# A change to a kernel

A Trainium2 kernel in raw Bass. Each change is traced through the code before it is run; then its result is given, and at the end why.

## The inputs

The reference program's inputs, by name, type and shape:

~~~text
x: float32 [64, 64, 128]
ctx_2048: float32 [64, 64, 256]
L0_xattn_w_qkv: float32 [384, 128]
L0_xattn_w_proj: float32 [128, 128]
L0_xattn_b_proj: float32 [128]
L0_ffn_router_w: float32 [8, 128]
L0_ffn_actor_w1: float32 [50, 128]
L0_ffn_actor_b1: float32 [50]
L0_ffn_actor_w2: float32 [6, 50]
L0_ffn_actor_b2: float32 [6]
L0_ffn_gate_w: float32 [8, 336, 128]
L0_ffn_up_w: float32 [8, 336, 128]
L0_ffn_down_w: float32 [8, 128, 336]
L1_xattn_Wq: float32 [128, 1024]
L1_xattn_Wkv: float32 [256, 2048]
L1_xattn_null_kv: float32 [2, 64]
L1_xattn_Wout: float32 [1024, 128]
L1_xattn_ln_scale: float32 [128]
L1_xattn_ln_bias: float32 [128]
L1_ffn_norm_weight: float32 [128]
L1_ffn_router_w: float32 [8, 128]
L1_ffn_sw1: float32 [128, 512]
L1_ffn_sb1: float32 [512]
L1_ffn_sw2: float32 [512, 128]
L1_ffn_sb2: float32 [128]
L1_ffn_ew1: float32 [8, 128, 512]
L1_ffn_eb1: float32 [8, 512]
L1_ffn_ew2: float32 [8, 512, 128]
L1_ffn_eb2: float32 [8, 128]
~~~

## The kernel

This version passes the check below. Parts that the changes do not touch are left out, as marked.

~~~python
from contextlib import ExitStack, contextmanager
from collections import namedtuple
from itertools import product
import numpy as np
import concourse.bass as bass
from concourse import mybir
F32 = mybir.dt.float32
F32R = mybir.dt.float32r
ALU = mybir.AluOpType
ACT = mybir.ActivationFunctionType
AX = mybir.AxisListType
P = 128
B, N, C = 64, 64, 128
UNITS = B * N // P
GROUP = 4
GROUPS = UNITS // GROUP
COLS = GROUP * P
# ... lines 18 to 22 left out
BAND = FOUR * D0
E = 8
# ... lines 25 to 27 left out
REST = HIDDEN0 - WHOLE * P
MIXED_AFTER = (0, 2, 4, 5, 7)
LN_EPS = 1e-5
ROW = C + 2
REGION = B * N
TILE = 512
TILES = 2 * B * N // TILE + E - 1
# ... lines 35 to 37 left out
        parts, at = [], m * P
# ... lines 39 to 59 left out
def stage(nc, earlier):
    with ExitStack() as ctx:
        taken, held = [], ExitStack()
        ctx.taken = taken
        ctx.sem = lambda name: taken.append(held.enter_context(nc.semaphore(name))) or taken[-1]
# ... lines 65 to 70 left out
        self.nc, self.at, self.end = nc, at, at + size
# ... lines 72 to 80 left out
    for which, steps in order:
# ... lines 82 to 85 left out
        self.sem, self.per = ctx.sem(name), per
    def credit(self, eng):
        eng.sem_inc(self.sem, 2 * self.per)
    def at(self, u, j=None):
        return u * self.per + (2 * self.per + (self.per if j is None else j))
# ... lines 91 to 94 left out
        self.slot, self.slot4 = m % 2, m % 4
# ... lines 96 to 124 left out
    def scalar(act):
        act.wait_ge(asked, 1)
        act.activation(root[:, :], tmp[:, 0, :], ACT.Sqrt).then_inc(rooted, 1)
    return vector, scalar, ready
def attention0(nc, earlier, x, stats, ident, headmask, x_in, w_qkvT, w_projT, b_proj, ctx_kT, ctx_v, consts,
               rows):
    with stage(nc, earlier) as ctx:
        def sb(name, shape, dt=F32):
            return ctx.enter_context(nc.sbuf_tensor("a_" + name, shape, dt))
        def ps(name, shape):
            return ctx.enter_context(nc.psum_tensor("a_" + name, shape, F32))
# ... lines 136 to 144 left out
        xn = sb("xn", [P, 2, C])
# ... lines 146 to 166 left out
        loaded, first_stats, zeroed, y_begun = sem("loaded"), sem("first_stats"), sem("zeroed"), sem("y_begun")
        values_begun = sem("values_begun")
        blanked, filled = sem("blanked"), sem("filled")
# ... lines 170 to 172 left out
        xn_done, biased = mark("xn_done"), mark("biased")
# ... lines 174 to 211 left out
        def _(pool):
# ... lines 213 to 218 left out
            def step(at, on):
# ... lines 220 to 222 left out
                slot, slot4 = at(0).slot, at(0).slot4
# ... lines 224 to 236 left out
                for b in range(2):
                    last = pool.tensor_tensor(
# ... lines 239 to 307 left out
        def _(pe):
# ... lines 309 to 313 left out
            def scores(a):
# ... lines 315 to 318 left out
                for b, t, i in product(range(2), range(2), range(FOUR)):
                    rows = slice(i * BAND, (i + 1) * BAND)
# ... lines 321 to 398 left out
        def _(dve):
# ... lines 400 to 419 left out
            def normalise(a, b):
                dve.wait_ge(turned.sem, turned.at(a.u, b + 1))
                if b == 0:
                    dve.wait_ge(oT_ps_done.sem, oT_ps_done.at(a.u - 1))
                dve.reciprocal(recip[:, b, :], o_ps[:, :, D0]).then_inc(recip_done.sem, 1)
                dve.wait_ge(recip_done.sem, recip_done.at(a.u, b + 1))
                dve.tensor_tensor(o[:, b, :, :], o_ps[:, :, 0:D0],
                                  recip[:, b, :].unsqueeze(2).to_broadcast([P, PAIRS, D0]),
                                  ALU.mult).then_inc(o_done.sem, 1)
# ... lines 429 to 453 left out
class Tally:
    AHEAD = 8
    def __init__(self, ctx, name):
        self.sem = ctx.sem(name)
    def credit(self, eng):
        eng.sem_inc(self.sem, self.AHEAD)
    def at(self, n):
        return self.AHEAD + n
class Routing:
    def __init__(self, nc, ctx):
        def sb(name, shape, dt=F32):
            return ctx.enter_context(nc.sbuf_tensor("route_" + name, shape, dt))
        self.sums = sb("sums", [P, 2, P], F32R)
        self.before = sb("before", [P, E, E])
        self.first_row = sb("first_row", [P, E])
        self.ids = sb("ids", [P, 2, UNITS])
        self.in_group = sb("in_group", [P, E])
        self.seen = sb("seen", [P, E], F32R)
# ... lines 472 to 474 left out
class SplitWeights:
    def __init__(self, nc, ctx, tag, jobs, nth, raw=None):
        self.jobs, self.slots, self.nth = jobs, 3, nth
# ... lines 478 to 483 left out
    def source(self, i):
        rows, n = self.jobs[i][2].shape
        return self.raw[0:rows, i % self.slots, 0:n]
    def wait(self, eng, n):
        by_pool = n // self.nth
        if by_pool:
            eng.wait_ge(self.pool_split, by_pool)
        eng.wait_ge(self.dve_split, n - by_pool)
    def sync(self, sp, first, last):
        for i in range(first, last):
            if i >= self.slots:
                self.wait(sp, i - self.slots + 1)
            sp.dma_start(self.source(i), self.jobs[i][2]).then_inc(self.landed[i % self.slots], 16)
    def scalar(self, act, first, last):
        for i in range(first, last):
            act.wait_ge(self.landed[i % self.slots], 16 * (i // self.slots + 1))
            act.activation(self.jobs[i][0], self.source(i), ACT.Copy).then_inc(self.hi_made, 1)
    def rest(self, eng, first, last, is_pool):
        for i in range(first, last):
            if (i % self.nth == self.nth - 1) == is_pool:
                hi, lo, _ = self.jobs[i]
                eng.wait_ge(self.hi_made, i + 1)
                eng.tensor_tensor(lo, self.source(i), hi.bitcast(F32), ALU.subtract
                                  ).then_inc(self.pool_split if is_pool else self.dve_split, 1)
    def share(self, s, steps):
        n = len(self.jobs)
        return n * s // steps, n * (s + 1) // steps
# ... lines 511 to 514 left out
def experts(nc, earlier, x, stats, ident, a, gates):
    tag = "b_"
    S = CHUNKS
# ... lines 518 to 522 left out
    WS = 4
# ... lines 524 to 526 left out
    START = 26
    READ = S + LAG
# ... lines 529 to 541 left out
    with stage(nc, earlier) as ctx:
        def sb(name, shape, dt=F32):
            return ctx.enter_context(nc.sbuf_tensor(tag + name, shape, dt))
        def ps(name, shape):
            return ctx.enter_context(nc.psum_tensor(tag + name, shape, F32))
        def sem(name):
            return ctx.sem(tag + name)
        def tally(name):
            return Tally(ctx, tag + name)
# ... lines 551 to 553 left out
        before = sb("before", [P, E, E])
        mean, rstd, shift = sb("mean", [P, UNITS]), sb("rstd", [P, UNITS]), sb("shift", [P, UNITS])
        xn = sb("xn", [P, GROUP, C])
# ... lines 557 to 575 left out
        small = ((ab1[:, :], a["b_ab1"]), (aw2[:, :], a["b_aw2T"]), (ab2[:, :], a["b_ab2"]),
# ... lines 577 to 579 left out
        t_ps, l_ps = ps("t", [P, COLS]), ps("l", [P, COLS])
        logit_ps = l_ps[:, 0:GROUP * 2 * E].rearrange("p (u n e) -> p u n e", n=2, e=E)
        loaded, shifted = sem("loaded"), sem("shifted")
        xn_done, xT_ps_done, xhi_done, xlo_done = (tally(n) for n in ("xn", "xT_ps", "xhi", "xlo"))
        router_done, summed, max_done, soft_done = (tally(n) for n in ("router", "summed", "max", "soft"))
# ... lines 585 to 594 left out
        jobs = pieces(rw[:, 0, :], rw[:, 1, :], a[tag + "rw"])
# ... lines 596 to 604 left out
        weights = SplitWeights(nc, ctx, tag + "sw", jobs, 3)
# ... lines 606 to 611 left out
        def due(n, offset):
            g, rest = divmod(n - offset, S)
# ... lines 614 to 792 left out
        def _(dve):
# ... lines 794 to 807 left out
            first = before[:, :, :].unsqueeze(1).to_broadcast([P, GROUP, E, E])
# ... lines 809 to 902 left out
def attention1(nc, ctx, earlier, room, arena, x, stats, ident, a, route, dest_rows):
# ... lines 904 to 907 left out
    def tally(name):
        return Tally(ctx, "c_" + name)
# ... lines 910 to 928 left out
    xn = sb("xn", [P, 4, C])
# ... lines 930 to 956 left out
    t_ps = arena[:, 4:6, :].rearrange("p b (r k) -> p (b r) k", k=P)
# ... lines 958 to 963 left out
    small = ((ln_w[:, :], a["c_ln_w"]), (ln_b[:, :], a["c_ln_b"]), (nk[:, :], a["c_nk"]), (nv[:, :], a["c_nv"]))
    loaded, zeroed, shifted, negated = sem("loaded"), sem("zeroed"), sem("shifted"), sem("negated")
# ... lines 966 to 972 left out
    p0_done, exp_done, summed, added, inverted = (tally(n) for n in ("p0", "exp", "summed", "added", "inverted"))
    scaled, probT_out = tally("scaled"), tally("probT_out")
    turned = [tally(f"turned{i}") for i in range(2)]
    valued, hi_o, lo_o = tally("valued"), tally("hi_o"), tally("lo_o")
    projected, y_out, y_turned = tally("projected"), tally("y_out"), tally("y_turned")
# ... lines 978 to 982 left out
    jobs = pieces(flat(wq_hi[:, :, :]), flat(wq_lo[:, :, :]), a["c_wq"], 512)
# ... lines 984 to 992 left out
    weights = SplitWeights(nc, ctx, "c_sw", jobs, 2, work)
# ... lines 994 to 998 left out
    r_var_done, r_root_done, r_scaled = tally("r_var"), tally("r_root"), tally("r_scaled")
    multiplied, reduced, logit_done, expo_done = (tally(n) for n in ("multiplied", "reduced", "logit", "expo"))
    prob_done, compared, masked, pos_done = (tally(n) for n in ("prob", "compared", "masked", "pos"))
    pos_taken, filled, dest_done = (tally(n) for n in ("pos_taken", "filled", "dest"))
# ... lines 1003 to 1021 left out
    def sync(sp):
        def context(p):
            if p >= 2:
                sp.wait_ge(lo_c.sem, lo_c.at(2 * p - 2))
            sp.dma_start(craw[:, p % 2, :, :], a["c_ctxT"][:, :, p * PAIR:(p + 1) * PAIR]).then_inc(c_in[p % 2], 16)
        weights.sync(sp, 0, 3)
        context(0)
        for dst, src in small:
            sp.dma_start(dst, src).then_inc(loaded, 16)
        weights.sync(sp, 3, WK)
        context(1)
        weights.sync(sp, WK, len(jobs))
        for p in range(2, 4):
            context(p)
        for dst, src in tables:
            sp.dma_start(dst, src).then_inc(tables_in, 16)
        for p in range(4, UNITS // 2):
            context(p)
        yield
# ... lines 1041 to 1120 left out
    def scalar(act):
# ... lines 1122 to 1125 left out
        def normalise(w):
            if is_unit(w):
                act.wait_ge(shifted, 1)
                act.wait_ge(turned_x.sem, turned_x.at(w - 3))
                act.activation(xn[:, w % 4, :], x[:, w, :], ACT.Identity, scale=rstd[:, w:w + 1],
                               bias=shift[:, w:w + 1]).then_inc(normed.sem, 1)
# ... lines 1132 to 1174 left out
        def out_turned(w):
# ... lines 1176 to 1178 left out
            if is_unit(w) and w % 2 == 0:
                act.wait_ge(null_out, 1)
                act.wait_ge(projected.sem, projected.at(w // 2 + 1))
                act.wait_ge(y_turned.sem, y_turned.at(w // 2))
                act.activation(yT[:, :], yT_ps, ACT.Identity, bias=y_null[:, 0:1]).then_inc(y_out.sem, 1)
# ... lines 1184 to 1188 left out
        def row_root(g):
            act.wait_ge(r_var_done.sem, r_var_done.at(g + 1))
            act.wait_ge(r_scaled.sem, r_scaled.at(g))
# ... lines 1192 to 1196 left out
        def fill(g):
            act.wait_ge(r_scaled.sem, r_scaled.at(g + 1))
# ... lines 1199 to 1204 left out
            m.then_inc(filled.sem, 1)
        act.wait_ge(loaded, 16 * len(small))
# ... lines 1207 to 1231 left out
    def tensor(pe):
# ... lines 1233 to 1239 left out
        def turn_x(w):
            if is_unit(w):
# ... lines 1242 to 1244 left out
                pe.transpose(xT_ps[:, 0, :], xn[:, w % 4, :], ident[:, :]).then_inc(turned_x.sem, 1)
        def queries(u, i):
            if is_qk(u):
                p, r0 = u // 2 + 1, u % 2 * QUADS + 2 * i
                if u == -2:
                    weights.wait(pe, WQ)
# ... lines 1251 to 1258 left out
        def keys(u, i):
            if is_qk(u):
                p, r0 = u // 2 + 1, u % 2 * QUADS + 2 * i
                if u == -2:
                    weights.wait(pe, WK)
# ... lines 1264 to 1270 left out
        def values_in(u, i):
            if is_v(u):
                w = u + 1
                p, cols = w // 2, slice(w % 2 * P, (w % 2 + 1) * P)
                if u == -1:
                    weights.wait(pe, WV)
# ... lines 1277 to 1285 left out
        def scores(w):
            if is_unit(w):
# ... lines 1288 to 1291 left out
                for r in range(PAIRS):
                    for b in range(2):
                        for par in range(2):
                            rows, at = head_rows[par], w % 2 * P + b * N
# ... lines 1296 to 1298 left out
        def turn_probs(w, i):
            if is_unit(w):
                pe.wait_ge(scaled.sem, scaled.at(2 * w + i + 1))
                pe.wait_ge(probT_out.sem, probT_out.at(2 * (w - 1) + i + 1))
# ... lines 1303 to 1305 left out
        def values(w, i):
            if is_unit(w):
                pe.wait_ge(probT_out.sem, probT_out.at(2 * w + i + 1))
                pe.wait_ge(v_out.sem, v_out.at(2 * w + i + 1))
                pe.wait_ge(lo_o.sem, lo_o.at(2 * w + i))
                if i == 0:
                    pe.wait_ge(lo_x.sem, lo_x.at(min(w + 6, UNITS)))
# ... lines 1313 to 1315 left out
                else:
                    pe.wait_ge(null_out, 1)
                    pe.wait_ge(y_out.sem, y_out.at(w // 2))
# ... lines 1319 to 1325 left out
                m.then_inc(valued.sem, 1)
        def project(w):
            if w == -2:
                weights.wait(pe, len(jobs))
# ... lines 1330 to 1334 left out
            if is_unit(w) and w % 2 == 0:
# ... lines 1336 to 1342 left out
                m.then_inc(projected.sem, 1)
        def turn_out(w):
            if is_unit(w) and w % 2 == 0:
                pe.wait_ge(y_out.sem, y_out.at(w // 2 + 1))
# ... lines 1347 to 1350 left out
        def positions(g, n):
            pe.wait_ge(masked.sem, masked.at(g + 1))
            pe.wait_ge(lo_x.sem, lo_x.at(min(n + 4, UNITS)))
# ... lines 1354 to 1377 left out
    def vector(dve):
# ... lines 1379 to 1385 left out
        dve.wait_ge(loaded, 16 * len(small))
# ... lines 1387 to 1392 left out
        def values_out(u, i):
            if is_v(u):
                w = u + 1
                dve.wait_ge(v_made.sem, v_made.at(v_count(u, i)))
                dve.wait_ge(valued.sem, valued.at(2 * (w - 3) + i + 1))
                dve.tensor_tensor(v[:, w % 3, i * 512:(i + 1) * 512].rearrange("p (h d) -> p h d", d=D1),
                                  p_ps[:, i, :].rearrange("p (h d) -> p h d", d=D1),
                                  nv[:, :].unsqueeze(1).to_broadcast([P, PAIRS, D1]), ALU.subtract).then_inc(v_out.sem, 1)
# ... lines 1401 to 1418 left out
        def sums(w):
            if is_unit(w):
                dve.wait_ge(exp_done.sem, exp_done.at(w + 1))
                dve.tensor_reduce(total[:, w % 2, :, :], prob[:, w % 2, :, :, :], AX.X, ALU.add).then_inc(summed.sem, 1)
        def add_null(w):
            if is_unit(w):
                dve.wait_ge(summed.sem, summed.at(w + 1))
                dve.wait_ge(p0_done.sem, p0_done.at(w + 1))
                dve.tensor_tensor(total[:, w % 2, :, :], total[:, w % 2, :, :], p0[:, w % 2, :, :], ALU.add
                                  ).then_inc(added.sem, 1)
        def invert(w):
            if is_unit(w):
                dve.wait_ge(added.sem, added.at(w + 1))
                dve.wait_ge(scaled.sem, scaled.at(2 * (w - 2) + 2))
                dve.reciprocal(recip[:, w % 2, :, :], total[:, w % 2, :, :]).then_inc(inverted.sem, 1)
        def out_lower(w, i):
            if is_unit(w):
                r = slice(i * QUADS, (i + 1) * QUADS)
                turn = lambda t: t[:, w // 2 % 2, r, w % 2, :, :].rearrange("p r b q -> p b r q")
                dve.wait_ge(hi_o.sem, hi_o.at(2 * w + i + 1))
                dve.tensor_tensor(turn(oT_lo), o_ps, turn(oT_hi).bitcast(F32), ALU.subtract).then_inc(lo_o.sem, 1)
# ... lines 1440 to 1496 left out
        def scales(g):
# ... lines 1498 to 1500 left out
            dve.scalar_tensor_tensor(out=route.shift[:, mine], in0=r_agg[:, :, 0], scalar=-1.0, in1=route.rstd[:, mine],
                                     op0=ALU.mult, op1=ALU.mult).then_inc(r_scaled.sem, 1)
# ... lines 1503 to 1505 left out
        def logits(g):
            per_row = lambda t: t[:, g * GROUP:(g + 1) * GROUP].unsqueeze(2).to_broadcast([P, GROUP, E])
            dve.wait_ge(reduced.sem, reduced.at(GROUP * (g + 1)))
            dve.wait_ge(r_scaled.sem, r_scaled.at(g + 1))
# ... lines 1510 to 1520 left out
        def choose(g):
            ahead = ge[:, :, :, :].rearrange("p u e j -> p u (e j)")
            beats = gt[:, :, :, :].rearrange("p u e j -> p u (e j)")
            first = route.before[:, :, :].rearrange("p e j -> p (e j)").unsqueeze(1).to_broadcast([P, GROUP, E * E])
# ... lines 1525 to 1578 left out
        for n in ticks:
# ... lines 1580 to 1595 left out
            if n in split_at:
                weights.rest(dve, *split_at[n], False)
# ... lines 1598 to 1607 left out
            tops(n + 1)
            yield
    marks = dict(q_made=q_made, k_made=k_made, v_made=v_made, v_out=v_out, subbed=subbed, probT_out=probT_out, valued=valued,
                 projected=projected, lo_o=lo_o, y_read=y_read, r_scaled=r_scaled, filled=filled, pos_taken=pos_taken)
    return Programs(sync, gpsimd, scalar, tensor, vector), marks, wait_scattered, scattered
# ... lines 1613 to 1623 stand in the diff
    XN = 3
    W = 2 * CH * P
    half = W // 2
    def sem(name):
        return ctx.sem(tag + name)
    def tally(name):
        return Tally(ctx, tag + name)
    def sb(room, name, shape, dt=F32):
        return rooms[room].sb(tag + name, shape, dt)
    sw_raw = sb("projections", "sw_raw", [P, 3 * half])
    up_shared, down_shared = (sb("projections", n, [P, W], F32R) for n in ("up_shared", "down_shared"))
    xg = sb("projections", "xg", [P, 2, GROUP, ROW])
    y_out = sb("projections", "y_out", [P, 2, GROUP, C])
    x_hi, x_lo = (sb("inputs", f"x_{n}", [P, XS, COLS], F32R) for n in ("hi", "lo"))
    xn = sb("inputs", "xn", [P, XN, GROUP, C])
# ... lines 1639 to 1644 stand in the diff
    b_slot = sb("projections", "b_slot", [P, WS + 1, 2 * CH])
    norm_w, dummy = sb("projections", "norm_w", [P, 1]), sb("projections", "dummy", [P, 2, GROUP])
    tail, pad = sb("projections", "tail", [P, 4, GROUP, 2]), sb("projections", "pad", [P, GROUP])
    back = sb("projections", "back", [P, TILES, GROUP], mybir.dt.int32)
    plan = sb("spare", "plan", [1, CH * 2 - 1 + E * E + 2 * (TILES - E)])
    over = sb("spare", "over", [1, E, CH * 2 - 1])
    extra, ends = sb("spare", "extra", [1, E]), sb("spare", "ends", [1, E])
    upto = sb("spare", "upto", [1, E, E])
    past = sb("spare", "past", [1, TILES - E, E])
    which, skipped, at_row = (sb("spare", n, [1, TILES - E]) for n in ("which", "skipped", "at_row"))
    tile_row, tile_expert = (sb("spare", n, [1, TILES - E], mybir.dt.int32) for n in ("tile_row", "tile_expert"))
    z_ps, y_ps, t_ps = arena[:, 0:3, :], arena[:, 3:5, :], arena[:, 5, :]
# ... lines 1657 to 1659 left out
    tile_no = plan[:, 7 + E * E:7 + E * E + TILES - E]
    tile_base = plan[:, 7 + E * E + TILES - E:]
    small = ((norm_w[:, :], a["d_norm"]), (dummy[:, :, :], a["dummy"]), (plan[:, :], a["plan"]),
             (b_shared[:, :], a["d_b"][:, 0:2 * CH]),
             (b_tab[:, :, :].rearrange("p e c -> p (e c)"), a["d_b"][:, 2 * CH:]))
    loaded = sem("loaded")
    xn_done, xT_done, xhi_done, xlo_done = (tally(n) for n in ("xn", "xT", "xhi", "xlo"))
    z_done, h_act, h_dve, hi_done, lo_done, down_done = (tally(n) for n in ("z", "h_act", "h_dve", "hi", "lo", "down"))
    y_done, fin_done, out_done, tail_done = (tally(n) for n in ("y", "fin", "out", "tail"))
    t_step, m_step = sem("t_step"), sem("m_step")
    totalled, counted, planned = sem("totalled"), sem("counted"), sem("planned")
    xg_in = [sem(f"xg_in{s}") for s in range(2)]
# ... lines 1672 to 1703 stand in the diff
        eng.wait_ge(h_act.sem, h_act.at(n - n // CH))
        eng.wait_ge(h_dve.sem, h_dve.at(n // CH))
    def wait_read(eng, s):
        if on_dve(s % CH):
# ... lines 1708 to 1728 stand in the diff
                else:
                    if t == E:
                        sp.wait_ge(planned, 2)
                    r = sp.value_load(tile_row[0:1, t - E:t - E + 1], min_val=0, max_val=E * REGION)
# ... lines 1733 to 1740 stand in the diff
                e = sp.value_load(tile_expert[0:1, i:i + 1], min_val=0, max_val=E - 1)
                sp.wait_ge(y_done.sem, y_done.at(k + 2 - WS))
                sp.dma_start(b_slot[:, i % (WS + 1), :], b_tab[:, bass.ds(e, 1), :].rearrange("p a f -> p (a f)")
                             ).then_inc(up_in[slot], 16)
# ... lines 1745 to 1752 stand in the diff
                             ).then_inc(down_in[slot], 16)
# ... lines 1754 to 1761 stand in the diff
            sp.wait_ge(added[s], 16 * GROUP * ((TILES + 1 - s) // 2))
# ... lines 1763 to 1787 stand in the diff
        def x_part(k):
# ... lines 1789 to 1801 stand in the diff
                act.wait_ge(down_done.sem, down_done.at(CH * j + CH))
                act.wait_ge(fin_done.sem, fin_done.at(j - 1))
                act.activation(y_sb[:, j % 2, :], y_ps[:, j % 2, :], ACT.Identity,
                               bias=bias(j, CH)).then_inc(y_done.sem, 1)
            if 0 <= s < CH * JOBS and not on_dve(c):
                act.wait_ge(z_done.sem, z_done.at(s + 1))
                act.wait_ge(lo_done.sem, lo_done.at(s + 1 - HF))
                act.activation(h[:, s % HF, :], z_ps[:, s % ZS, :], ACT.Relu,
                               bias=bias(k, c)).then_inc(h_act.sem, 1)
            if 0 <= s - 1 < CH * JOBS:
                q = s - 1
# ... lines 1813 to 1822 stand in the diff
        for m in (xT_done, z_done, down_done, fin_done):
            m.credit(pe)
        def three(dst, hi, lo, m_hi, m_lo, start=True, stop=True):
            pe.matmul(dst, hi, m_hi, start=start, stop=False)
            pe.matmul(dst, hi, m_lo, start=False, stop=False)
            return pe.matmul(dst, lo, m_hi, start=False, stop=stop)
        def turn(dst, source):
            for i in range(GROUP):
                m = pe.transpose(dst[:, i * P:(i + 1) * P], source(i), ident[:, :])
            return m
        def up(k, c):
            s = CH * k + c
# ... lines 1835 to 1847 stand in the diff
            three(z_ps[:, s % ZS, :], block_of(w, 0, c), block_of(w, 1, c),
                  x_hi[:, k % XS, :], x_lo[:, k % XS, :]).then_inc(z_done.sem, 1)
        def down(k, c):
# ... lines 1851 to 1878 stand in the diff
                    pe.wait_ge(marks["y_read"].sem, marks["y_read"].at(UNITS // 2))
                pe.wait_ge(y_done.sem, y_done.at(j + 1))
                pe.wait_ge(out_done.sem, out_done.at(j))
                turn(f_ps, lambda i: y_sb[:, j % 2, i * P:(i + 1) * P]).then_inc(fin_done.sem, 1)
            s = CH * k + c
            if 0 <= k < JOBS:
                up(k, c)
            if 0 <= s - LAG < CH * JOBS:
                down((s - LAG) // CH, (s - LAG) % CH)
            yield
    def vector(dve):
        for m in (xn_done, xlo_done, h_dve, lo_done, out_done, tail_done, summed):
            m.credit(dve)
        links = {t_step: 0, m_step: 0}
        def link(ins, chain):
            links[chain] += 1
# ... lines 1895 to 1902 stand in the diff
                                      ALU.mult, ALU.add)
            m.then_inc(xn_done.sem, 1)
        def x_part(k):
            dve.wait_ge(xhi_done.sem, xhi_done.at(k + 1))
            dve.scalar_tensor_tensor(out=x_lo[:, k % XS, :], in0=t_ps, scalar=norm_w[:, 0:1],
                                     in1=x_hi[:, k % XS, :].bitcast(F32), op0=ALU.mult, op1=ALU.subtract
                                     ).then_inc(xlo_done.sem, 1)
        def tile_map():
            n = TILES - E
            wide = lambda t: t[:, :].unsqueeze(1).to_broadcast([1, n, E])
            dve.wait_ge(counted, 1)
            link(dve.tensor_tensor(over[:, :, :], count_ps[0:1, :].unsqueeze(2).to_broadcast([1, E, 7]),
                                   thresholds.unsqueeze(1).to_broadcast([1, E, 7]), ALU.is_gt), m_step)
            link(dve.tensor_reduce(extra[:, :], over[:, :, :], AX.X, ALU.add), m_step)
            link(dve.tensor_tensor(upto[:, :, :], up_to, extra[:, :].unsqueeze(1).to_broadcast([1, E, E]), ALU.mult),
                 m_step)
            link(dve.tensor_reduce(ends[:, :], upto[:, :, :], AX.X, ALU.add), m_step)
            link(dve.tensor_tensor(past[:, :, :], wide(ends), tile_no.unsqueeze(2).to_broadcast([1, n, E]), ALU.is_le),
# ... lines 1921 to 1923 left out
            link(dve.tensor_reduce(skipped[:, :], past[:, :, :], AX.X, ALU.add), m_step)
            link(dve.scalar_tensor_tensor(out=at_row[:, :], in0=skipped[:, :], scalar=-float(TILE), in1=tile_base,
                                          op0=ALU.mult, op1=ALU.add), m_step)
            link(dve.scalar_tensor_tensor(out=at_row[:, :], in0=which[:, :], scalar=float(REGION), in1=at_row[:, :],
# ... lines 1928 to 1938 stand in the diff
                dve.tensor_scalar(h[:, s % HF, :], z_ps[:, s % ZS, :], bias(k, c), 0.0,
                                  ALU.add, ALU.max).then_inc(h_dve.sem, 1)
            q = s - 2
            if 0 <= q < CH * JOBS:
                dve.wait_ge(hi_done.sem, hi_done.at(q + 1))
# ... lines 1944 to 1993 stand in the diff
    with stage(nc, earlier) as ctx:
        base = nc.sbuf_base
        room = Room(nc, base, nc.sbuf_usable_end - base)
        arena = ctx.enter_context(nc.psum_tensor("cd_arena", [P, 8, 512], F32))
        first, marks, wait_rows, scattered = attention1(nc, ctx, earlier, room, arena, x, stats, ident, a, route, rows)
        finished = [s for s in ctx.taken if s not in scattered]
        earlier.held.close()
        at = base
        rooms = {}
        for name, size in (("projections", 24 * KB), ("inputs", 28 * KB), ("heads", 32 * KB), ("outputs", 69 * KB),
                           ("last", 24 * KB)):
            rooms[name] = Room(nc, at, size)
# ... lines 2006 to 2016 stand in the diff
            in_turn([(0, alone)] + order, first.sync(sp), second.sync(sp))
        @block.gpsimd
        def _(pool):
            in_turn([(0, alone)] + order, first.gpsimd(pool), second.gpsimd(pool))
        @block.scalar
        def _(act):
            in_turn([(0, alone - 1)] + order, first.scalar(act), second.scalar(act))
        @block.tensor
        def _(pe):
            in_turn([(0, alone)] + order, first.tensor(pe), second.tensor(pe))
        @block.vector
        def _(dve):
            in_turn([(0, alone)] + order, first.vector(dve), second.vector(dve))
    earlier.sems = [s for s in earlier.sems if s not in finished]
def program(nc, a, rows, gates, planes, out):
    with ExitStack() as ctx:
        earlier = Earlier()
        x = ctx.enter_context(nc.sbuf_tensor("x_resid", [P, UNITS, C], F32))
        stats = ctx.enter_context(nc.sbuf_tensor("x_stats", [P, UNITS, 6], F32))
        ident = ctx.enter_context(nc.sbuf_tensor("identity", [P, P], F32))
# ... lines 2037 to 2040 left out
        route = Routing(nc, ctx)
# ... lines 2042 to 2047 left out
def layout(inp):
# ... lines 2049 to 2058 left out
    order = np.array([e * HIDDEN0 + first + r for parts in chunk_plan() for e, first, count in parts
# ... lines 2060 to 2104 left out
def kernel(**inputs):
# ... lines 2106 to 2111 left out
    rows = nc.dram_tensor("rows_dram", (E * REGION + TILE, ROW), F32, kind="Internal").ap()
    gates = nc.dram_tensor("gates_dram", (GROUPS, E, COLS), F32, kind="Internal").ap()
    planes = nc.dram_tensor("planes_dram", (2 * (B * N + TILE), C), F32, kind="Internal").ap()
# ... lines 2115 to 2118 left out
~~~

## The check

Each version is built for the chip and then run in the instruction-level simulator with its race detector on. The run must end, and the outputs must be finite and agree with the reference within bounds. A version can fail by a data race, a semaphore race, a deadlock, NaN or inf, wrong values, a read of memory that it has not written, or a refusal by the build. The simulator fills memory that was never written with NaN and refuses most reads of bytes that still belong to an earlier tile.

## Change 1, to the kernel above

~~~diff
--- before.py
+++ after.py
@@ -1613,11 +1613,7 @@
 def sorted_experts(nc, ctx, rooms, arena, x, ident, a, rows, planes, out, route, marks, wait_rows, finished):
     tag = "d_"
     CH = 4
-    JOBS = GROUPS + TILES
-    FIRST = GROUPS
-    MOVED = GROUPS + E
-    LEAD = 1
-    START = LEAD + 1
+    JOBS = TILES + GROUPS
     LAG = 4
     ZS, HF, HS, XS = 3, 4, 6, 4
     WS = 3
@@ -1639,6 +1635,7 @@
     y_sb = sb("inputs", "y_sb", [P, 2, COLS])
     h = sb("heads", "h", [P, HF, COLS])
     h_hi, h_lo = (sb("heads", f"h_{n}", [P, HS, COLS], F32R) for n in ("hi", "lo"))
+    summands = nc.alloc_sbuf_tensor_at(tag + "summands", [P, GROUPS, 2, GROUP, C], F32, offset=rooms["outputs"].at)
     tab = sb("outputs", "tab", [P, E, 2, W], F32R)
     up_slot, down_slot = (sb("last", f"{n}_slot", [P, WS, W], F32R) for n in ("up", "down"))
     b_shared, b_tab = sb("projections", "b_shared", [P, 2 * CH]), sb("projections", "b_tab", [P, E, 2 * CH])
@@ -1672,32 +1669,29 @@
     up_in, down_in = ([sem(f"{n}_in{s}") for s in range(WS)] for n in ("up", "down"))
     stored, summed = sem("stored"), tally("summed")
     fetched = [sem(f"fetched{g}") for g in range(GROUPS)]
+    joined = tally("joined")
     added = [sem(f"added{s}") for s in range(2)]
     jobs = []
-    for e in range(E + 1):
+    for e in [*range(1, E + 1), 0]:
         for m, (shared, name) in enumerate(((up_shared, "d_w"), (down_shared, "d_wd"))):
             row = tab[:, e - 1, m, :] if e else shared[:, :]
             jobs += pieces(row[:, 0:half], row[:, half:W], a[name][:, e * half:(e + 1) * half])
     weights = SplitWeights(nc, ctx, tag + "sw", jobs, 3, sw_raw)
-    EARLY = 2
-    def share(k, c):
-        if k == -START:
-            return (0, EARLY) if c == 0 else (0, 0)
-        n, steps = len(jobs) - EARLY, 7 * CH
-        s = min(k * CH + c, steps)
-        if s < 0:
-            return (0, 0)
-        return EARLY + n * s // steps, EARLY + n * min(s + 1, steps) // steps
+    PREP = len(jobs)
     def parts(shared, m, slots, k):
-        if k < FIRST:
+        if k >= TILES:
             return shared[:, :]
-        return tab[:, k - FIRST, m, :] if k < MOVED else slots[:, (k - MOVED) % WS, :]
+        return tab[:, k, m, :] if k < E else slots[:, (k - E) % WS, :]
     def block_of(row, lo, c):
         return row[:, lo * half + c * P:lo * half + (c + 1) * P]
     def bias(k, c):
-        if k < FIRST:
+        if k >= TILES:
             return b_shared[:, c:c + 1]
-        return b_tab[:, k - FIRST, c:c + 1] if k < MOVED else b_slot[:, (k - MOVED) % (WS + 1), c:c + 1]
+        return b_tab[:, k, c:c + 1] if k < E else b_slot[:, (k - E) % (WS + 1), c:c + 1]
+    def plane(g, n):
+        return summands[:, g, n, :, :]
+    def join_step(g):
+        return divmod(CH * (TILES + 4) + 1 + 2 * g, CH)
     def on_dve(c):
         return c == CH - 1
     def wait_h(eng, n):
@@ -1708,21 +1702,21 @@
             eng.wait_ge(h_dve.sem, h_dve.at((s + 1) // CH))
         else:
             eng.wait_ge(h_act.sem, h_act.at(s + 1 - (s + 1) // CH))
-    steps = list(product(range(-START, JOBS + 2), range(CH)))
+    steps = list(product(range(-1, JOBS + 2), range(CH)))
     def sync(sp):
         sp.wait_ge(marks["q_made"].sem, marks["q_made"].at(2 * UNITS))
         sp.wait_ge(marks["k_made"].sem, marks["k_made"].at(2 * UNITS))
-        weights.sync(sp, 0, EARLY)
+        weights.sync(sp, 0, 1)
         for dst, src in small:
             sp.dma_start(dst, src).then_inc(loaded, 16)
-        weights.sync(sp, EARLY, len(jobs))
+        weights.sync(sp, 1, len(jobs))
         def load(k):
-            if FIRST <= k + 2 < JOBS:
-                t = k + 2 - FIRST
+            t = k + 1 if k < 0 else k + 2
+            if 0 <= t < TILES:
                 if t == 0:
                     for g in range(GROUPS - 2, GROUPS):
                         wait_rows(sp, g)
-                sp.wait_ge(xT_done.sem, xT_done.at(k + 1))
+                sp.wait_ge(xT_done.sem, xT_done.at(t - 1))
                 sp.wait_ge(tail_done.sem, tail_done.at(t - 1))
                 if t < E:
                     block_rows = rows[t * REGION:t * REGION + TILE, :]
@@ -1733,8 +1727,11 @@
                     block_rows = rows[bass.ds(r, TILE), :]
                 sp.dma_start(xg[:, t % 2, :, :], block_rows.rearrange("(u p) f -> p u f", p=P)
                              ).then_inc(xg_in[t % 2], 16)
-            if MOVED <= k + 2 < JOBS:
-                i, slot = k + 2 - MOVED, (k + 2 - MOVED) % WS
+        def load_second():
+            sp.dma_start(xg[:, 1, :, :], rows[REGION:REGION + TILE, :].rearrange("(u p) f -> p u f", p=P)).then_inc(xg_in[1], 16)
+        def copy(k):
+            if E <= k + 2 < TILES:
+                i, slot = k + 2 - E, (k + 2 - E) % WS
                 if i == 0:
                     sp.wait_ge(planned, 2)
                     weights.wait(sp, len(jobs))
@@ -1745,8 +1742,8 @@
                 sp.wait_ge(z_done.sem, z_done.at(CH * (k + 2 - WS) + CH))
                 sp.dma_start(up_slot[:, slot, :].bitcast(F32), tab[:, bass.ds(e, 1), 0, :].rearrange("p a f -> p (a f)").bitcast(F32)
                              ).then_inc(up_in[slot], 16)
-            if MOVED <= k + 1 < JOBS:
-                i, slot = k + 1 - MOVED, (k + 1 - MOVED) % WS
+            if E <= k + 1 < TILES:
+                i, slot = k + 1 - E, (k + 1 - E) % WS
                 e = sp.value_load(tile_expert[0:1, i:i + 1], min_val=0, max_val=E - 1)
                 sp.wait_ge(y_done.sem, y_done.at(k + 1 - WS + 1))
                 sp.dma_start(down_slot[:, slot, :].bitcast(F32), tab[:, bass.ds(e, 1), 1, :].rearrange("p a f -> p (a f)").bitcast(F32)
@@ -1754,8 +1751,11 @@
         for k, c in steps:
             if c == 0:
                 load(k)
-            if FIRST + 5 <= k < FIRST + 9:
-                for s in finished[(4 * (k - FIRST - 5) + c)::16]:
+                if k < 0:
+                    load_second()
+                copy(k)
+            if 5 <= k < 9:
+                for s in finished[(4 * (k - 5) + c)::16]:
                     sp.sem_clear(s)
             yield
         for s in range(2):
@@ -1763,25 +1763,32 @@
         for g in range(GROUPS):
             for n in range(2):
                 first = n * B * N + g * COLS
-                sp.dma_start(tab[:, g, n, 0:COLS].bitcast(F32).rearrange("p (u f) -> p u f", f=C),
-                             planes[first:first + COLS, :].rearrange("(u p) f -> p u f", p=P)).then_inc(fetched[g], 16)
+                sp.dma_start(plane(g, n), planes[first:first + COLS, :].rearrange("(u p) f -> p u f", p=P)
+                             ).then_inc(fetched[g], 16)
         for g in range(GROUPS):
-            sp.wait_ge(summed.sem, summed.at(2 * g + 2))
+            sp.wait_ge(summed.sem, summed.at(g + 1))
+            sp.wait_ge(out_done.sem, out_done.at(TILES + g + 1))
             sp.dma_start(out[g * COLS:(g + 1) * COLS, :].rearrange("(u p) f -> p u f", p=P),
                          x[:, g * GROUP:(g + 1) * GROUP, :]).then_inc(stored, 16)
         sp.wait_ge(stored, 16 * GROUPS)
     def gpsimd(pool):
+        joined.credit(pool)
+        for i in range(PREP):
+            weights.rest(pool, i, i + 1, True)
+            yield
         for k, c in steps:
-            weights.rest(pool, *share(k, c), True)
-            t = k - 2 - FIRST
+            t = k - 2
             if 0 <= t < TILES and c == 0:
-                pool.wait_ge(out_done.sem, out_done.at(FIRST + t + 1))
+                pool.wait_ge(out_done.sem, out_done.at(t + 1))
                 pool.wait_ge(tail_done.sem, tail_done.at(t + 1))
                 for u in range(GROUP):
                     pool.indirect_dma_start(
                         planes, bass.IndirectOffsetOnAxis(ap=back[:, t, u:u + 1], axis=0),
                         y_out[:, t % 2, u, :], None).then_inc(added[t % 2], 16)
             yield
+        for g in range(GROUPS):
+            pool.wait_ge(fetched[g], 32)
+            pool.tensor_tensor(plane(g, 0), plane(g, 0), plane(g, 1), ALU.add).then_inc(joined.sem, 1)
     def scalar(act):
         for m in (xhi_done, h_act, hi_done, y_done):
             m.credit(act)
@@ -1789,13 +1796,15 @@
             act.wait_ge(xT_done.sem, xT_done.at(k + 1))
             act.wait_ge(z_done.sem, z_done.at(CH * max(k - XS + 1, 0)))
             act.activation(x_hi[:, k % XS, :], t_ps, ACT.Copy, scale=norm_w[:, 0:1]).then_inc(xhi_done.sem, 1)
+        for i in range(PREP):
+            if i == 0:
+                act.wait_ge(marks["valued"].sem, marks["valued"].at(2 * UNITS))
+            if i == 6:
+                act.wait_ge(marks["projected"].sem, marks["projected"].at(UNITS // 2))
+            weights.scalar(act, i, i + 1)
+            yield
+        act.wait_ge(loaded, 16 * len(small))
         for k, c in steps:
-            if (k, c) == (0, 0):
-                act.wait_ge(marks["valued"].sem, marks["valued"].at(2 * UNITS))
-                act.wait_ge(marks["projected"].sem, marks["projected"].at(UNITS // 2))
-            weights.scalar(act, *share(k, c))
-            if (k, c) == (-START, 0):
-                act.wait_ge(loaded, 16 * len(small))
             s = CH * k + c
             if c == 0 and 0 <= k - 2:
                 j = k - 2
@@ -1813,10 +1822,7 @@
                 wait_h(act, q + 1)
                 act.wait_ge(down_done.sem, down_done.at(q + 1 - HS))
                 act.activation(h_hi[:, q % HS, :], h[:, q % HF, :], ACT.Copy).then_inc(hi_done.sem, 1)
-            g = k + LEAD
-            if 0 <= g < GROUPS and c == 1:
-                x_part(g)
-            if FIRST <= k + 1 < JOBS and c == (3 if k + 1 == FIRST else 1):
+            if k + 1 < JOBS and c == 1:
                 x_part(k + 1)
             yield
     def tensor(pe):
@@ -1835,13 +1841,14 @@
             if c == 0:
                 pe.wait_ge(xlo_done.sem, xlo_done.at(k + 1))
                 if k == 0:
-                    weights.wait(pe, EARLY)
                     pe.wait_ge(marks["v_out"].sem, marks["v_out"].at(2 * UNITS))
                     pe.wait_ge(marks["subbed"].sem, marks["subbed"].at(UNITS))
-                if k == FIRST:
+                if k < E:
+                    weights.wait(pe, 2 * k + 2)
+                elif k < TILES:
+                    pe.wait_ge(up_in[(k - E) % WS], 32 * ((k - E) // WS + 1))
+                elif k == TILES:
                     weights.wait(pe, len(jobs))
-                if k >= MOVED:
-                    pe.wait_ge(up_in[(k - MOVED) % WS], 32 * ((k - MOVED) // WS + 1))
             if s >= ZS:
                 wait_read(pe, s - ZS)
             w = parts(up_shared, 0, up_slot, k)
@@ -1851,28 +1858,29 @@
             s = CH * k + c
             if c == 0:
                 pe.wait_ge(y_done.sem, y_done.at(k - 1))
-                if k >= MOVED:
-                    pe.wait_ge(down_in[(k - MOVED) % WS], 16 * ((k - MOVED) // WS + 1))
+                if E <= k < TILES:
+                    pe.wait_ge(down_in[(k - E) % WS], 16 * ((k - E) // WS + 1))
             pe.wait_ge(lo_done.sem, lo_done.at(s + 1))
             w = parts(down_shared, 1, down_slot, k)
             three(y_ps[:, k % 2, :], block_of(w, 0, c), block_of(w, 1, c), h_hi[:, s % HS, :], h_lo[:, s % HS, :],
                   c == 0, c == CH - 1).then_inc(down_done.sem, 1)
+        for i in range(PREP):
+            yield
+        pe.wait_ge(marks["probT_out"].sem, marks["probT_out"].at(2 * UNITS))
         for k, c in steps:
-            g = k + LEAD
-            if 0 <= g < GROUPS and c == 0:
-                if g == 0:
-                    pe.wait_ge(marks["probT_out"].sem, marks["probT_out"].at(2 * UNITS))
-                pe.wait_ge(xn_done.sem, xn_done.at(g + 1))
-                pe.wait_ge(xlo_done.sem, xlo_done.at(g))
-                turn(t_ps, lambda i: xn[:, g % XN, i, :]).then_inc(xT_done.sem, 1)
-            if (k, c) == (FIRST + 1, 0):
+            if (k, c) == (1, 0):
                 pe.wait_ge(totalled, 1)
                 pe.matmul(count_ps, route.sums[:, 1, :], route.seen[:, :], start=True, stop=True).then_inc(counted, 1)
-            if FIRST <= k + 1 < JOBS and c == (3 if k + 1 == FIRST else 1):
-                t = k + 1 - FIRST
+            t = k + 1
+            if t < TILES and c == 1:
                 pe.wait_ge(xg_in[t % 2], 16 * (t // 2 + 1))
-                pe.wait_ge(xlo_done.sem, xlo_done.at(k + 1))
+                pe.wait_ge(xlo_done.sem, xlo_done.at(t))
                 turn(t_ps, lambda i: xg[:, t % 2, i, 2:]).then_inc(xT_done.sem, 1)
+            if TILES <= t < JOBS and c == 0:
+                g = t - TILES
+                pe.wait_ge(xn_done.sem, xn_done.at(g + 1))
+                pe.wait_ge(xlo_done.sem, xlo_done.at(t))
+                turn(t_ps, lambda i: xn[:, g % XN, i, :]).then_inc(xT_done.sem, 1)
             if 0 <= k - 2 and c == 2:
                 j = k - 2
                 if j == 0:
@@ -1895,8 +1903,7 @@
             ins.then_inc(chain, 1)
             dve.wait_ge(chain, links[chain])
         def normalise(g):
-            dve.wait_ge(marks["r_scaled"].sem, marks["r_scaled"].at(g + 1))
-            dve.wait_ge(xT_done.sem, xT_done.at(g - XN + 1))
+            dve.wait_ge(xT_done.sem, xT_done.at(TILES + g - XN + 1))
             for i in range(GROUP):
                 u = g * GROUP + i
                 m = dve.tensor_scalar(xn[:, g % XN, i, :], x[:, u, :], route.rstd[:, u:u + 1], route.shift[:, u:u + 1],
@@ -1928,11 +1935,13 @@
                                           op0=ALU.mult, op1=ALU.add), m_step)
             dve.tensor_scalar(tile_row[:, :], at_row[:, :], float(E * REGION), None, ALU.min).then_inc(planned, 1)
             dve.tensor_scalar(tile_expert[:, :], which[:, :], float(E - 1), None, ALU.min).then_inc(planned, 1)
+        for i in range(PREP):
+            weights.rest(dve, i, i + 1, False)
+            yield
+        dve.wait_ge(loaded, 16 * len(small))
+        dve.tensor_tensor(route.seen[:, :], route.seen[:, :].bitcast(F32), route.in_group[:, :], ALU.add).then_inc(totalled, 1)
         for k, c in steps:
-            weights.rest(dve, *share(k, c), False)
             s = CH * k + c
-            if (k, c) == (-START, 0):
-                dve.wait_ge(loaded, 16 * len(small))
             if 0 <= s < CH * JOBS and on_dve(c):
                 dve.wait_ge(z_done.sem, z_done.at(s + 1))
                 dve.wait_ge(lo_done.sem, lo_done.at(s + 1 - HF))
@@ -1944,50 +1953,45 @@
                 dve.wait_ge(down_done.sem, down_done.at(q + 1 - HS))
                 dve.tensor_tensor(h_lo[:, q % HS, :], h[:, q % HF, :], h_hi[:, q % HS, :].bitcast(F32),
                                   ALU.subtract).then_inc(lo_done.sem, 1)
-            if 0 <= k + START < GROUPS and c == 0:
-                normalise(k + START)
-            if 0 <= k + LEAD < GROUPS and c == 1:
-                x_part(k + LEAD)
-            if (k, c) == (FIRST, 2):
-                dve.tensor_tensor(route.seen[:, :], route.seen[:, :].bitcast(F32), route.in_group[:, :], ALU.add
-                                  ).then_inc(totalled, 1)
-            if (k, c) == (FIRST + 1, 2):
+            if TILES <= k + 2 < JOBS and c == 0:
+                normalise(k + 2 - TILES)
+            if TILES <= k + 1 < JOBS and c == 1:
+                x_part(k + 1)
+            if (k, c) == (1, 2):
                 tile_map()
             if 0 <= k - 2 and c == 3:
                 j = k - 2
                 dve.wait_ge(fin_done.sem, fin_done.at(j + 1))
                 f = f_ps.rearrange("p (u f) -> p u f", f=C)
-                if j < GROUPS:
-                    tiles = x[:, j * GROUP:(j + 1) * GROUP, :]
-                    dve.wait_ge(marks["filled"].sem, marks["filled"].at(j + 1))
+                if j >= TILES:
+                    g = j - TILES
+                    tiles = x[:, g * GROUP:(g + 1) * GROUP, :]
                     dve.tensor_tensor(tiles, f, tiles, ALU.add).then_inc(out_done.sem, 1)
                 else:
-                    t = j - FIRST
-                    if t >= 2:
-                        dve.wait_ge(added[t % 2], 16 * GROUP * (t // 2))
-                    dve.wait_ge(tail_done.sem, tail_done.at(t + 1))
-                    dve.tensor_tensor(y_out[:, t % 2, :, :], f, tail[:, t % 4, :, 1:2].to_broadcast([P, GROUP, C]),
+                    if j >= 2:
+                        dve.wait_ge(added[j % 2], 16 * GROUP * (j // 2))
+                    dve.wait_ge(tail_done.sem, tail_done.at(j + 1))
+                    dve.tensor_tensor(y_out[:, j % 2, :, :], f, tail[:, j % 4, :, 1:2].to_broadcast([P, GROUP, C]),
                                       ALU.mult).then_inc(out_done.sem, 1)
-            if FIRST <= k + 1 < JOBS and c == (3 if k + 1 == FIRST else 2):
-                x_part(k + 1)
-                t = k + 1 - FIRST
+            t = k + 1
+            if t < TILES and c == 2:
+                x_part(t)
                 dve.wait_ge(xg_in[t % 2], 16 * (t // 2 + 1))
                 if t >= 4:
-                    dve.wait_ge(out_done.sem, out_done.at(FIRST + t - 3))
+                    dve.wait_ge(out_done.sem, out_done.at(t - 3))
                 link(dve.tensor_copy(tail[:, t % 4, :, :], xg[:, t % 2, :, 0:2]), t_step)
                 link(dve.scalar_tensor_tensor(out=pad[:, :], in0=tail[:, t % 4, :, 0], scalar=0.0, in1=dummy[:, t % 2, :],
                                               op0=ALU.is_equal, op1=ALU.mult), t_step)
                 dve.scalar_tensor_tensor(out=back[:, t, :], in0=pad[:, :], scalar=-1.0, in1=tail[:, t % 4, :, 0],
                                          op0=ALU.add, op1=ALU.add).then_inc(tail_done.sem, 1)
+            for g in range(GROUPS):
+                if (k, c) == join_step(g):
+                    tiles = x[:, g * GROUP:(g + 1) * GROUP, :]
+                    dve.wait_ge(joined.sem, joined.at(g + 1))
+                    dve.wait_ge(xn_done.sem, xn_done.at(g + 1))
+                    dve.wait_ge(out_done.sem, out_done.at(min(TILES + g + 1, k - 2)))
+                    dve.tensor_tensor(tiles, tiles, plane(g, 0), ALU.add).then_inc(summed.sem, 1)
             yield
-        for g in range(GROUPS):
-            tiles = x[:, g * GROUP:(g + 1) * GROUP, :]
-            dve.wait_ge(fetched[g], 32)
-            for n in range(2):
-                dve.tensor_tensor(tiles, tiles, tab[:, g, n, 0:COLS].bitcast(F32).rearrange("p (u f) -> p u f", f=C), ALU.add
-                                  ).then_inc(summed.sem, 1)
-                if n == 0:
-                    dve.wait_ge(summed.sem, summed.at(2 * g + 1))
     return Programs(sync, gpsimd, scalar, tensor, vector)
 KB = 1024
 def second_half(nc, earlier, x, stats, ident, a, rows, planes, out, route):
@@ -2006,11 +2010,8 @@
             at += size
         rooms["spare"] = room
         second = sorted_experts(nc, ctx, rooms, arena, x, ident, a, rows, planes, out, route, marks, wait_rows, finished)
-        order = [(1, 4), (0, 1), (1, 4)] + [(0, 1), (1, 3)] * 5 + [(0, 1), (1, 1)] * 3
-        for quarters in (1, 2, 1, 2, 1, 2, 1, 2, 2):
-            order += [(0, 1), (1, quarters)]
-        order.append((1, 4 * (TILES + 3)))
-        alone = 38
+        alone = 39
+        order = [(0, 1), (1, 1)] * 16 + [(0, 2), (1, 500)]
         block = ctx.block()
         @block.sync
         def _(sp):
~~~

### Trace

1. Hunks in order.
- Constants: JOBS is TILES+GROUPS = 23+8 = 31; routed tiles come first.
- `summands` is [P,8,2,4,128] F32, 32 KiB, at the start of "outputs", over `tab`.
- `joined` is a new tally; jobs now run experts 1 to 8, then 0; `share` gives way to PREP; `parts`, `bias`, `join_step` are re-indexed.
- sync: `load`, `load_second`, `copy`, earlier `sem_clear`, fetch into `summands`, and an added wait on `out_done` before each store.
- gpsimd: PREP loop, scatter index, and a final add of the two planes.
- scalar, tensor: PREP loops, waits moved, x parts and turns re-indexed.
- vector: PREP, earlier `route.seen`, `normalise` late, out step split by `j >= TILES`, joins inside the loop, old final loop removed with its `summed` wait.
- second_half: `alone` 39 and a new order.

2. Weights. Does each tile find its weights? EARLY=2 covered the shared pair, so one job per row. Tile k uses jobs 2k and 2k+1; `weights.wait(pe, 2 * k + 2)` covers them for k<8. Shared jobs are the last two; `elif k == TILES` waits for all. The copies at k+2>=8 wait for all before reading `tab`. These close.

3. Loads. At k=-1, `load` takes t=0 with its `wait_rows`, and `load_second` takes t=1 behind it on the same queue. At k=0, t=2 reuses slot 0 and waits `xT_done.at(1)` and `tail_done.at(1)`. At k=20, t=22 waits for 21 of each. Both xg readers of a slot, turn and tail copy, are covered. Slot counts `16 * (t // 2 + 1)` match one DMA per t.

4. Does `summands` overwrite live `tab` bytes? Its DMAs follow `sp.wait_ge(added[s], ...)`: 12 scatters on slot 0 and 11 on slot 1, so all 23 tiles. Tile 22's scatter needs `out_done.at(23)`, which rests on down of tile 22 and on both slot copies that PE waited for. All `tab` readers have ended. The shared jobs that follow read `up_shared` and `down_shared` in "projections". `tab` is allocated next in the same room, and nothing in "outputs" is printed before it. The alias holds.

5. Can the join deadlock? DVE at (27,1) waits `joined.at(1)`; Pool gives it after `fetched[0]` reaches 32, which needs the scatter of tile 22, which needs DVE's out at (24,3). That is earlier on DVE. Sync's steps need nothing later. No cycle. The Pool add has SBUF operands only and is legal.

6. Moved waits. `filled` and `r_scaled` are gone from DVE; the rows that come from them reach DVE through `wait_rows`, xg and later chains, long before `normalise(0)` at (21,0). ACT's `valued` wait is emitted after 39 first steps, as before; `projected` moves later, to i=6. Whether `tab[0..2]` overlays bytes still read by projection, and which bank `count_ps` uses at (1,0), rests on lines left out.

7. x tiles: is each group's pair of updates ordered? Two DVE writers now touch x[g]: the out add at k=25+g, c=3 (`dve.tensor_tensor(tiles, f, tiles, ALU.add)`), and the join at `join_step(g)` = divmod(109+2g, 4). Joins fall at (27,1), (27,3), (28,1), (28,3), (29,1), (29,3), (30,1), (30,3). Outs fall at (25,3), (26,3), (27,3), (28,3), (29,3), (30,3), (31,3), (32,3). The join waits `out_done.at(min(TILES + g + 1, k - 2))`; out of group g is number 24+g.
- g=0: min(24,25)=24, covers out 0.
- g=1: min(25,25)=25, covers.
- g=2: min(26,26)=26, covers.
- g=3 at (28,3): the join block stands after the out block, so out 3 (number 27, j=26) has just been issued in the same step. The wait is min(27,26)=26. That is met by out 2, and out 3 is not awaited.

8. Does anything else order out 3 before join 3? Between them DVE has no other compute instruction at c=3: the h and lo work stands earlier in the step, `x_part` and the tail need other c. The other waits are `joined.at(4)`, from Pool and the fetch, and `xn_done.at(4)`, issued at (24,0). Neither depends on out 3. Join 3 reads and rewrites x[:,12:16,:], which out 3 writes. The Trainium skill's VectorE page says the DRAIN does not make a same-engine read after write safe and that a semaphore, among other things, removes the hazard. The passing code agrees: every such pair has a wait, as in `link` and in the removed `dve.wait_ge(summed.sem, summed.at(2 * g + 1))` between two adds into the same tiles. This stays open.

9. The other direction, groups 4 to 7, joins before out. Join 4 at (29,1), out 4 at (29,3), j=27. Out 4 waits `fin_done.at(28)`, whose turn waits `y_done.at(28)` and `out_done.at(27)`, the latter from (28,3). `y_done.at(28)` needs down number 112, hence lo number 112, issued at (28,1). The h instruction at (29,3) waits `lo_done.at(116)`, issued at (29,1) ahead of the join, and its `z_done` and the later `hi_done` reach no further. Nothing waits for join 4, whose `summed` only sync reads. Out 4 reads x after an unawaited write: a second open pair.

10. Groups 5, 6, 7. Join 5 at (29,3) precedes lo at (30,1), which the h at (30,3) awaits (`lo_done.at(120)`) before out 5. Join 6 at (30,1) precedes out j=28, which turn 29 awaits. Join 7 precedes out j=29, which turn 30 awaits. If later DVE completion implies earlier, these close; only 3 and 4 remain.

11. Stores. Sync waits `summed.at(g+1)` and `out_done.at(TILES+g+1)`, so no store runs early. The values would be right in strict program order, since the two adds commute; the fault is ordering alone.

12. Weighing. No deadlock or illegal operand appears in the printed lines. The unordered DVE accesses to x in groups 3 and 4 are fixed by the program text on every schedule, group 3 being met first, at (28,3). With the race detector on, a data race on x is the expected first failure; the remaining doubt is the lines left out.

Verdict before the run: it fails with a data race (chance of passing: 10 in 100).

### Result

The version failed with a data race.

~~~text
RaceCondition: Single-core race (core 0)
READ(x_resid) without proper synchronization with prior op WRITE(x_resid) which is DVE instruction #2086, but this READ is only synchronized with DVE instructions through #2080.
Prior Instruction I-26341 : DVE TensorTensor wait:S[d_fin]>=35 out=[dt.float32@x_resid_set+1536:[[4096, 128], [1, 512]]] in=[dt.float32@cd_arena_set+3584:[[4096, 128], [1, 512]], dt.float32@x_resid_set+1536:[[4096, 128], [1, 512]]] op=AluOpType.add  update:S[d_out]++1
Current Instruction I-26345 : DVE TensorTensor wait:S[d_out]>=34 out=[dt.float32@x_resid_set+1536:[[4096, 128], [1, 512]]] in=[dt.float32@x_resid_set+1536:[[4096, 128], [1, 512]], dt.float32@d_summands_11943_set+3072:[[8192, 128], [1, 512]]] op=AluOpType.add  update:S[d_summed]++1
~~~

## Trying a fix

Steps 7 and 8 found this: offset 1536 is group 3; the prior out add waits d_fin 35 = 8 + 27, and the current join waits d_out 34 = 8 + 26, one short. The join needs 35; out 4 (step 9) needs its own join awaited.

~~~diff
--- before.py
+++ after.py
@@ -1967,4 +1967,6 @@
                     g = j - TILES
                     tiles = x[:, g * GROUP:(g + 1) * GROUP, :]
+                    if join_step(g) < (k, c):
+                        dve.wait_ge(summed.sem, summed.at(g + 1))
                     dve.tensor_tensor(tiles, f, tiles, ALU.add).then_inc(out_done.sem, 1)
                 else:
@@ -1990,5 +1992,5 @@
                     dve.wait_ge(joined.sem, joined.at(g + 1))
                     dve.wait_ge(xn_done.sem, xn_done.at(g + 1))
-                    dve.wait_ge(out_done.sem, out_done.at(min(TILES + g + 1, k - 2)))
+                    dve.wait_ge(out_done.sem, out_done.at(min(TILES + g + 1, k - 1 if c == CH - 1 else k - 2)))
                     dve.tensor_tensor(tiles, tiles, plane(g, 0), ALU.add).then_inc(summed.sem, 1)
             yield
~~~

At c=3 the join now counts the out add issued in the same step, so group 3 waits for out number 27. Groups 4 to 7 join first, and each of their out adds now waits for its own join. Every awaited increment stands earlier on DVE, so no new cycle arises. The remaining risk is a fault hidden behind the first, in the stores or on the reused `tab` bytes. Chance of passing: 88 in 100.

The patched version passed the check.

The run confirms that both pairs of adds on `x` are ordered in every group; the patched version was not run on a chip. The patch cures the fault and keeps the joins inside the loop. The raised count also makes joins 5 and 7 wait for outs 4 and 5, which write other tiles, so that overlap is given up. The two hunks ran together: neither is proven alone, and the waits for groups 5 to 7 may be spare.

## Why change 1 failed

Two updates of one tile need the second to wait for the first's completion; issue order on DVE is not counted as that. Before the change the joins stood after the loop behind `fetched[g]`. That fetch follows the last scatters, whose `out_done` waits cover every earlier out add, and `summed` ordered the two adds inside a group.

The VectorE page says the DRAIN does not make a same-engine read after write safe. Its stale cases, though, read late-written data at once, while here both instructions walk the same 512 elements in order. Harm on a chip is unsettled, and not run.

The trace in hindsight. Step 7 decided it, with step 8 closing the alternatives; both hold. One slip does not bear on the verdict: step 1 lists `join_step` among the re-indexed functions, but the diff adds it new.

The second pair, group 4 in step 9, recounts as open: join at (29,1), out at (29,3), nearest wait `lo_done.at(116)`, issued before the join. No run shows it alone, since the check stopped earlier and the patched version has a `summed` wait there.

Step 2's one job per row is inferred, `pieces` being left out. Step 6 left open the overlay of `tab` and the bank of `count_ps`; the patched version keeps those lines, so the check raises no objection to them.

To carry over. When two DVE updates of one tile move into a software-pipelined loop, tabulate both schedules per group and check each wait's count at the step where they coincide and where their order flips. For the check, issue order on DVE does not replace a wait that covers the earlier update's completion. That wait may be direct, or come through a chain of waits that rests on that update or on a later DVE compute instruction, as in step 10.
